# A change to a kernel

A Trainium2 kernel in raw Bass. Each change is traced through the code before it is run; then its result is given, and at the end why.

## The inputs

From the reference program:

~~~python
kernel_name = 'mk_adj_preln_d1_adj_r2_d31cf9'
_drawn_inputs = setup_inputs
def setup_inputs(seed: int=0):
    np.random.seed(seed)
    _w = jnp.asarray
    def _rec_inputs():
        import jax
        import jax.numpy as jnp
        _gk = jax.random.key(seed)
        x = 7.22e-05 + 1 * jax.random.normal(jax.random.fold_in(_gk, 1), (32, 256, 512), jnp.float32)
        _w = (1.0 + jnp.arange(256, dtype=jnp.float32)) ** (-0.5)
        _w = _w / _w.mean()
        _pij = jnp.clip(0.03125 * _w[:, None] * _w[None, :], 0.0, 1.0)
        _a = jax.random.uniform(jax.random.fold_in(_gk, 2), (32, 256, 256)) < _pij
        _a = jnp.logical_or(_a, jnp.swapaxes(_a, -1, -2))
        _a = jnp.logical_or(_a, jnp.eye(256, dtype=bool))
        _af = _a.astype(jnp.float32)
        _af = _af * jax.random.uniform(jax.random.fold_in(_gk, 3), (32, 256, 256), jnp.float32, 0.05, 4.42607)
        adj = _af
        return (x, adj)
    x, adj = _rec_inputs()
    def _L0_gnn_setup():
        import jax, jax.numpy as jnp
        import numpy as np
        NUM_HEADS = 16
        key = jax.random.key(seed)
        ks = jax.random.split(key, 7)
        B, N, D = (16, 256, 512)
        return {'x': jax.random.normal(ks[0], (B, N, D), dtype=jnp.float32), 'spatial_encoding': jax.random.normal(ks[1], (B, N, N), dtype=jnp.float32), 'edge_encoding': jax.random.normal(ks[2], (B, N, N), dtype=jnp.float32), 'Wq': jax.random.normal(ks[3], (D, D), dtype=jnp.float32) * D ** (-0.5), 'Wk': jax.random.normal(ks[4], (D, D), dtype=jnp.float32) * D ** (-0.5), 'Wv': jax.random.normal(ks[5], (D, D), dtype=jnp.float32) * D ** (-0.5), 'Wo': jax.random.normal(ks[6], (D, D), dtype=jnp.float32) * D ** (-0.5)}
    _L0_gnn_all = _L0_gnn_setup()
    _L0_gnn_in = {k: v for k, v in _L0_gnn_all.items() if k in ('Wq', 'Wk', 'Wv', 'Wo')}
    del _L0_gnn_all
    return {'x': x, 'adj': adj, 'L0_gnn_Wq': _L0_gnn_in['Wq'], 'L0_gnn_Wk': _L0_gnn_in['Wk'], 'L0_gnn_Wv': _L0_gnn_in['Wv'], 'L0_gnn_Wo': _L0_gnn_in['Wo']}
def setup_inputs(seed=0):
    import zlib
    import numpy as np
    out = dict(_drawn_inputs(seed))
    spreads = {}
    factors = {'L0_gnn_Wq': 2.92, 'L0_gnn_Wk': 2.868}
    for name, (base, spread) in spreads.items():
        noise = np.random.default_rng([zlib.crc32(name.encode()), seed]).standard_normal(out[name].shape)
        drawn = base * np.exp(spread * noise) if base else spread * noise
        out[name] = jnp.asarray(drawn.astype(out[name].dtype))
    for name, factor in factors.items():
        out[name] = (out[name] * factor).astype(out[name].dtype)
    return out
~~~

## The kernel

This version passes the check below. Parts that the changes do not touch are left out, as marked.

~~~python
from contextlib import ExitStack
import concourse.bass as bass
from concourse import mybir
ALU = mybir.AluOpType
ACT = mybir.ActivationFunctionType
AX_X = mybir.AxisListType.X
F32 = mybir.dt.float32
F32R = mybir.dt.float32r
F16 = mybir.dt.float16
I32 = mybir.dt.int32
P = 128
HEADS = 16
EPS = 1e-5
GREATEST = 3.4e38
EXPONENT = 0x7F800000
LEAST_SCALE = 2.0 ** -100
W_TOP, H_TOP = 2.0 ** 14, 2.0 ** 9
PRODUCTS = {"qk": 24, "v": 12, "y": 12, "h": 4, "o": 4}
JOBS = {
    0: [("qk", 3, 0, 0, 12)],
    1: [("qk", 3, 0, 12, 24), ("v", 2, 0, 0, 2)],
    2: [("v", 2, 0, 2, 12), ("v", 3, 0, 0, 3)],
    3: [("v", 3, 0, 3, 12), ("o", 1, -1, 0, 4)],
    4: [("h", 0, 1, 0, 4), ("y", 0, -1, 0, 6)],
    5: [("y", 0, -1, 6, 9), ("h", 1, 1, 0, 4), ("y", 0, -1, 9, 12)],
    6: [("qk", 0, 1, 0, 12)],
    7: [("qk", 0, 1, 12, 24)],
    8: [("qk", 1, 1, 0, 12)],
    9: [("qk", 1, 1, 12, 24)],
    10: [("qk", 2, 1, 0, 12)],
    11: [("qk", 2, 1, 12, 24)],
    12: [("y", 1, -1, 0, 6)],
    13: [("y", 1, -1, 6, 12), ("o", 0, 0, 0, 4)],
    14: [("v", 0, 1, 0, 12)],
    15: [("v", 1, 1, 0, 12)],
}
ORDER = [j[:2] for hh in range(HEADS) for j in JOBS[hh] if j[3] == 0]
BANK = {job: i % 2 for i, job in enumerate(ORDER)}
LAST_JOBS = {15: [("y", 0, 0, 0, 6), ("y", 1, 0, 0, 6)]}
PER_BATCH = {"h": 2, "qk": 4, "v": 4, "o": 2, "y": 2}
AHEAD = 3
SCORE_BANK = [hh % 3 for hh in range(HEADS - 1)] + [1]
def bank_before(hh):
    return next(n for n in range(1, HEADS) if SCORE_BANK[hh - n] == SCORE_BANK[hh])
def jobs_at(hh, first, last):
    here = [j for j in JOBS[hh] if not (first and j[2] < 0) and not (last and j[2] > 0)]
    return here + (LAST_JOBS.get(hh, []) if last else [])
def ended_before(hh, first, last):
    if hh:
        return [j[:3] for j in jobs_at(hh - 1, first, last)
                if j[4] == PRODUCTS[j[0]]]
    return [(kind, n, d - 1) for kind, n, d, _, end in JOBS[HEADS - 1]
            if end == PRODUCTS[kind] and not (first and d < 1)]
def attention_block(nc, x, adj, wq, wk, wv, wo_t, out):
    B, N, D = x.shape
    NT = N // P
    KT = D // P
    HD = D // HEADS
    G = P // HD
    HALF = D // 2
    HH = HEADS // 2
    VW = 2 * HD + 2
    ONES, LOW = HD, HD + 1
    FREE = 3 * HD
    PAIRS = HEADS // 2
    UNTOP = 1.0 / (W_TOP * H_TOP)
    HALF_SCALE = 0.5 * float(D) ** -0.5
    STACKED = 16 * 3
# ... lines 69 to 72 left out
    with ExitStack() as ctx:
        def sb(name, shape, dt=F32):
            return ctx.enter_context(nc.sbuf_tensor(name, shape, dt))
        def psum(name):
            return ctx.enter_context(nc.psum_tensor(name, [P, 512], F32))
        def sem(name):
            return ctx.enter_context(nc.semaphore(name))
        WQ, WK, WV = range(3)
# ... lines 81 to 84 left out
        TURNS = [(WQ, 0), (WK, 0), (WV, 0), (WV, 1), (WQ, 1), (WK, 1)]
        x_in = sb("x_in", [P, NT, D])
        x_res = sb("x_res", [P, NT, D])
        h = sb("h", [P, NT, D])
        y = sb("y", [P, NT, D])
        hT_hi = sb("hT_hi", [P, KT, N], F16)
        hT_lo = sb("hT_lo", [P, KT, N], F16)
        qk_parts = sb("qk_parts", [P, 2, 4, 2, N], F32R)
        qk_stack = sb("qk_stack", [3 * HD, 2, G, 2, 2, N], F32R)
        v_parts = sb("v_parts", [P, NT, HEADS, VW], F16)
# ... lines 95 to 97 left out
        BOUND = N // 4
# ... lines 99 to 110 left out
        EXTENT, SCALE, UNSCALE = range(3)
# ... lines 112 to 116 left out
        minus_mean = sb("minus_mean", [P, NT])
        minus_half = sb("minus_half", [P, NT])
        rstd = sb("rstd", [P, NT])
        ident = sb("ident", [P, P])
# ... lines 121 to 136 left out
        stats_done, moments = sem("stats_done"), sem("moments")
        mean_turned, eps_added = sem("mean_turned"), sem("eps_added")
        rstd_ready, h_ready = sem("rstd_ready"), sem("h_ready")
        ended = {k: sem(f"ended_{k}") for k in PER_BATCH}
        high = {k: sem(f"high_{k}") for k in PER_BATCH if k != "y"}
        taken = {k: sem(f"taken_{k}") for k in PER_BATCH}
        o_scaled = sem("o_scaled")
# ... lines 144 to 154 left out
        block = ctx.enter_context(nc.Block())
        def settled(engine, name):
            engine.sem_inc(went_on[name], 1)
        def weight_waits(engine, i, half):
            engine.wait_ge(w_split, TURNS.index((i, half)) + 1)
        def bank(kind, n, b):
            if isinstance(b, int) and (kind, n, b) == ("h", 1, 0):
                return 1 - BANK[kind, n]
            if isinstance(b, int) and (kind, n, b) == ("o", 1, B - 1):
                return 2
            return BANK[kind, n]
        def count(kind, n, b):
            return b * PER_BATCH[kind] + (n + 1)
        def head_no(b, hh):
            return b * HEADS + hh
# ... lines 170 to 172 left out
        def _(sp):
            def stack(half, b, first):
                sp.wait_ge(taken["qk"], count("qk", 2 * half + 1, b))
                settled(sp, "sp")
                if not first:
                    sp.wait_ge(scores_ready, head_no(b, 0) + (HH * (half + 1) - HEADS))
                    settled(sp, "sp")
                for j in range(G):
                    for r, pair in enumerate((slice(1, 3), slice(0, 3, 2), slice(1, 4, 2))):
                        sp.dma_start(qk_stack[HD * r:HD * (r + 1), half, j, :, :, :].bitcast(F32),
                                     qk_parts[HD * j:HD * (j + 1), half, pair, :, :].bitcast(F32)
                                     ).then_inc(stacked[j], 16)
            def load_tokens(b):
                sp.wait_ge(h_ready, b)
                settled(sp, "sp")
                sp.dma_start(x_in[:, :, :], x_d[b]).then_inc(x_loaded, 16)
            sp.dma_start(x_in[:, :, :], x_d[0]).then_inc(x_loaded, 16)
            w_d = [w.rearrange("(c p) k -> p c k", p=P) for w in (wq, wk, wv)]
            for i, half in TURNS:
                sp.dma_start(w_in[i][:, 2 * half:2 * half + 2, :], w_d[i][:, 2 * half:2 * half + 2, :]
                             ).then_inc(w_loaded[i][half], 16)
            sp.dma_start(adj_in[:, :, :], adj_d[0]).then_inc(adj_loaded, 16)
            for half in range(2):
                sp.dma_start(wo_in[half][:, :, :],
                             wo_t.rearrange("(k p) n -> p k n", p=P)[:, 2 * half:2 * half + 2, :]
                             ).then_inc(wo_loaded[half], 16)
            sp.dma_start(x_res[:, :, :], x_d[0]).then_inc(res_loaded, 16)
            load_tokens(1)
            stack(0, 0, True)
            def body(b, first, last):
                if not last:
                    sp.wait_ge(adj_copied, b + 1)
                    settled(sp, "sp")
                    sp.dma_start(adj_in[:, :, :], adj_d[b + 1]).then_inc(adj_loaded, 16)
                stack(1, b, first)
                if not (last or isinstance(b, int) and b + 2 == B):
                    load_tokens(b + 2)
                if not first:
                    store(b - 1, 0)
                if not last:
                    stack(0, b + 1, False)
                if not first:
                    store(b - 1, 1)
                    sp.dma_start(x_res[:, :, :], x_d[b]).then_inc(res_loaded, 16)
            def store(b, t):
                sp.wait_ge(y_ready, b * NT + (t + 1))
                settled(sp, "sp")
                sp.dma_start(out_d[b, :, t, :], y[:, t, :]).then_inc(stored[t], 16)
            body(0, True, False)
            with sp.Fori(1, B - 2) as b:
# ... lines 223 to 230 left out
        def _(pe):
            last_in = {}
            def begin(kind, n, d, b):
                i = bank(kind, n, b + d)
                if i in last_in:
                    was, m, e = last_in[i]
                    pe.wait_ge(taken[was], count(was, m, b + e))
                last_in[i] = (kind, n, d)
            def product(dst, lhs, rhs, start, stop):
                terms = [(k, a, c) for k in range(KT) for a, c in ((0, 0), (0, 1), (1, 0))]
                for i in range(max(start, 0), min(stop, len(terms))):
                    k, a, c = terms[i]
                    end = nc.tensor.matmul(dst, lhs[a](k), rhs[c](k), start=i == 0, stop=i == len(terms) - 1)
                return end
            hT = (hT_hi, hT_lo)
            oT = (oT_hi, oT_lo)
            def job(kind, n, d, start, stop, b):
                ps = job_ps[bank(kind, n, b + d)]
                if start == 0:
                    begin(kind, n, d, b)
                if kind == "h":
                    if n == 0 and start == 0:
                        pe.wait_ge(h_ready, b + (d + 1))
                    for k, t in [divmod(i, NT) for i in range(start, stop)]:
                        end = nc.tensor.transpose(ps[:, k * N + t * P:k * N + (t + 1) * P],
                                                  h[:, t, (2 * n + k) * P:(2 * n + k + 1) * P], ident[:, :])
                elif kind == "qk":
                    half = PRODUCTS["qk"] // 2
                    if n == 0 and start == 0:
                        pe.wait_ge(taken["h"], count("h", 0, b + d))
                    if n == 0 and start <= half // 2 < stop:
                        pe.wait_ge(taken["h"], count("h", 1, b + d))
                    for i, w in enumerate((WQ, WK)):
                        if start < (i + 1) * half and stop > i * half:
                            end = product(ps[:, i * N:(i + 1) * N],
                                          [lambda k, w=m: w[:, k, n * P:(n + 1) * P] for m in (w_hi[w], w_lo[w])],
                                          [lambda k, v=v: v[:, k, :] for v in hT], start - i * half, stop - i * half)
                elif kind == "v":
                    t, half = n % NT, n // NT
                    end = product(ps[:, 0:HALF], [lambda k, v=v: v[:, k, t * P:(t + 1) * P] for v in hT],
                                  [lambda k, w=w: w[:, k, half * HALF:(half + 1) * HALF] for w in (w_hi[WV], w_lo[WV])],
                                  start, stop)
                elif kind == "o":
                    if start == 0:
                        pe.wait_ge(o_ready, (b + d) * PAIRS + 4 * (n + 1))
                    for k, t in [divmod(i, NT) for i in range(start, stop)]:
                        end = nc.tensor.transpose(ps[:, k * N + t * P:k * N + (t + 1) * P],
                                                  o[:, t, (2 * n + k) * P:(2 * n + k + 1) * P], ident[:, :])
                else:
                    half = PRODUCTS["y"] // 2
                    if n == 0 and start == 0:
                        pe.wait_ge(taken["o"], count("o", 0, b + d))
                    if n == 0 and start <= half < stop:
                        pe.wait_ge(taken["o"], count("o", 1, b + d))
                    end = product(ps[:, :], [lambda k, v=v: v[:, k, n * P:(n + 1) * P] for v in oT],
                                  [lambda k, w=w: w[:, k, :] for w in (wo_hi, wo_lo)], start, stop)
                if stop == PRODUCTS[kind]:
                    end.then_inc(ended[kind], 1)
# ... lines 289 to 323 left out
            def turn(i, half):
                at = TURNS.index((i, half))
                pe.wait_ge(w_scaled, at + 1)
                if at >= 3:
                    pe.wait_ge(w_split, at - 2)
                for k in range(KT):
                    for t in range(2):
                        col = (k % 2) * HALF + t * P
                        end = nc.tensor.transpose(turn_ps[at % 3][k // 2][:, col:col + P],
                                                  w_in[i][:, 2 * half + t, k * P:(k + 1) * P], ident[:, :])
                end.then_inc(w_turned, 1)
            pe.wait_ge(constants, 3)
            for n in range(2):
                job("h", n, 0, 0, 4, 0)
            turn(WQ, 0)
            turn(WK, 0)
            weight_waits(pe, WQ, 0)
            job("qk", 0, 0, 0, 12, 0)
            weight_waits(pe, WK, 0)
            job("qk", 0, 0, 12, 24, 0)
            job("qk", 1, 0, 0, 24, 0)
# ... lines 345 to 347 left out
            turn(WK, 1)
            weight_waits(pe, WV, 0)
            job("v", 0, 0, 0, 12, 0)
            weight_waits(pe, WK, 1)
# ... lines 352 to 355 left out
            def body(b, first, last):
                for hh in range(HEADS):
                    transpose_probs(b, hh, first and hh < 2)
                    if hh + AHEAD < HEADS:
                        scores(b, hh + AHEAD)
                    elif not last:
                        scores(b + 1, hh + AHEAD - HEADS)
                    for was in range(hh - 2, hh) if hh % 2 == 0 else ():
                        if was >= 0:
                            values(b, was, first and was < 2)
                        elif not first:
                            values(b - 1, HEADS + was, False)
                    for kind, n, d, start, stop in jobs_at(hh, first, last):
                        job(kind, n, d, start, stop, b)
                for i, (kind, n, d) in last_in.items():
                    last_in[i] = (kind, n, d - 1)
# ... lines 372 to 382 left out
        def _(act):
            def scale_weight(i, half):
                act.wait_ge(w_scales, TURNS.index((i, half)) + 1)
                for k in range(2 * half, 2 * half + 2):
                    end = nc.scalar.activation(w_in[i][:, k, :], w_in[i][:, k, :], ACT.Copy,
                                               scale=w_scale[:, i, UNSCALE, k:k + 1])
                end.then_inc(w_scaled, 1)
            def high_weight(i, half):
                at = TURNS.index((i, half))
                act.wait_ge(w_turned, at + 1)
                for j in range(2):
                    end = nc.scalar.activation(w_hi[i][:, 2 * j:2 * j + 2, half * HALF:(half + 1) * HALF],
                                               turn_ps[at % 3][j][:, :].rearrange("p (k n) -> p k n", k=2), ACT.Copy)
                end.then_inc(w_high, 1)
            def high_out_weight(half):
                act.wait_ge(o_scaled, half + 1)
                nc.scalar.activation(wo_hi[:, 2 * half:2 * half + 2, :], wo_in[half][:, :, :],
                                     ACT.Copy).then_inc(wo_high, 1)
            def take(kind, n, b, early=False):
                ps = job_ps[bank(kind, n, b)]
                if kind == "y" and not (isinstance(b, int) and b == 0):
                    act.wait_ge(stored[n], b * 16)
                act.wait_ge(ended[kind], count(kind, n, b))
                if kind == "h":
                    nc.scalar.activation(hT_hi[:, 2 * n:2 * n + 2, :], ps[:, :].rearrange("p (k n) -> p k n", k=2),
                                         ACT.Relu).then_inc(high["h"], 1)
                elif kind == "qk":
                    nc.scalar.activation(qk_parts[:, n // 2, 1, n % 2, :], ps[:, 0:N], ACT.Copy,
                                         scale=q_scale[:, n:n + 1])
                    nc.scalar.activation(qk_parts[:, n // 2, 2, n % 2, :], ps[:, N:2 * N], ACT.Copy,
                                         scale=UNTOP).then_inc(high["qk"], 1)
                elif kind == "v":
                    t, half = n % NT, n // NT
                    if not early:
                        act.wait_ge(pv_done, head_no(b, 0) + (HH * (half + 1) - HEADS))
                    nc.scalar.activation(v_parts[:, t, half * HH:(half + 1) * HH, 0:HD],
                                         ps[:, 0:HALF].rearrange("p (h d) -> p h d", d=HD), ACT.Copy,
                                         scale=UNTOP).then_inc(high["v"], 1)
                elif kind == "o":
                    nc.scalar.activation(oT_hi[:, 2 * n:2 * n + 2, :], ps[:, :].rearrange("p (k n) -> p k n", k=2),
                                         ACT.Copy).then_inc(high["o"], 1)
                else:
                    nc.scalar.activation(y[:, n, :], ps[:, :], ACT.Copy).then_inc(taken["y"], 1)
            def copy_outputs(b, pair, early):
                act.wait_ge(pv_done, head_no(b, 2 * pair + 2))
                if not early:
                    act.wait_ge(o_ready, b * PAIRS + (pair - 1))
                nc.scalar.activation(o_raw[pair % 2][:, :, :],
                                     o_ps[:, :].rearrange("p (q c) -> p q c", c=P)[:, :, 0:LOW + HD],
                                     ACT.Copy).then_inc(o_copied, 1)
            def exponentials(b, hh, early):
                act.wait_ge(shifted, head_no(b, hh) + 1)
                if not early:
                    act.wait_ge(pT_ready, head_no(b, hh) - 1)
                for t in range(NT):
                    end = nc.scalar.activation(probs[hh % 2][:, t, :], minus[hh // 2 % 2][:, hh % 2, t, :], ACT.Exp,
                                               bias=bounds[:, hh // 2 % 4, 2 * (hh % 2) + t, BOUND:BOUND + 1],
                                               scale=-1.0)
                end.then_inc(exp_done, 1)
            def high_probs(b, hh, early):
                act.wait_ge(pT_ready, head_no(b, hh) + 1)
                if not early:
                    act.wait_ge(pv_done, head_no(b, hh) - 3)
                nc.scalar.activation(pT_hi[hh % 4][:, :, :], pT_ps[hh % 2][:, :].rearrange("p (m n) -> p m n", m=NT),
                                     ACT.Copy).then_inc(pT_high, 1)
            def copy_adj(b):
                act.wait_ge(adj_loaded, (b + 1) * 16)
                if not (isinstance(b, int) and b == 0):
                    act.wait_ge(shifted, head_no(b, 0))
                nc.scalar.activation(adj_now[:, :, :], adj_in[:, :, :], ACT.Copy).then_inc(adj_copied, 1)
            scale_weight(WQ, 0)
            scale_weight(WK, 0)
            for n in range(2):
                take("h", n, 0)
            high_weight(WQ, 0)
            high_weight(WK, 0)
            scale_weight(WV, 0)
            scale_weight(WV, 1)
            act.wait_ge(q_scales, 1)
            for n in range(2):
                take("qk", n, 0, True)
# ... lines 464 to 471 left out
            high_out_weight(0)
            act.wait_ge(q_scales, 2)
            take("qk", 2, 0, True)
            high_out_weight(1)
            exponentials(0, 0, True)
            def body(b, first, last):
                for hh in range(HEADS):
                    if hh % 2:
                        if hh > 1:
                            copy_outputs(b, hh // 2 - 1, first and hh < 7)
                        elif not first:
                            copy_outputs(b - 1, PAIRS - 1, False)
                    if hh + 1 < HEADS:
                        exponentials(b, hh + 1, first and hh + 1 < 2)
                    elif not last:
                        exponentials(b + 1, 0, False)
                    for kind, n, d in ended_before(hh, first, last):
                        take(kind, n, b + d, first and (kind, d) in (("v", 0), ("qk", 0)))
                    if hh == HEADS - 3 and not last:
                        copy_adj(b + 1)
                    high_probs(b, hh, first and hh < 4)
            body(0, True, False)
            with act.Fori(1, B - 1) as b:
                body(b, False, False)
            body(B - 1, False, True)
            copy_outputs(B - 1, PAIRS - 1, False)
            take("o", 1, B - 1)
            for n in range(NT):
                take("y", n, B - 1)
        @block.vector
        def _(dve):
            def moments_of(b):
                dve.wait_ge(x_loaded, (b + 1) * 16)
                for t in range(NT):
                    end = nc.vector.bn_stats(stats[:, t, :], x_in[:, t, :])
                end.then_inc(stats_done, 1)
                dve.wait_ge(stats_done, b + 1)
                settled(dve, "dve")
                for t in range(NT):
                    end = nc.vector.bn_aggr(mean_var[:, t, :], stats[:, t, :])
                end.then_inc(moments, 1)
            def weight_scales(i, half):
                part = slice(2 * half, 2 * half + 2)
                at = 3 * TURNS.index((i, half))
                dve.wait_ge(w_loaded[i][half], 16)
                nc.vector.tensor_reduce(w_scale[:, i, EXTENT, part], w_in[i][:, part, :], AX_X, ALU.max,
                                        apply_absolute_value=True).then_inc(w_extent, 1)
                dve.wait_ge(w_extent, at + 1)
                nc.vector.tensor_scalar(w_scale[:, i, EXTENT, part], w_scale[:, i, EXTENT, part], LEAST_SCALE,
                                        1.0 / W_TOP, ALU.max, ALU.mult).then_inc(w_extent, 1)
                dve.wait_ge(w_extent, at + 2)
                nc.vector.tensor_scalar(w_scale[:, i, SCALE, part].bitcast(I32),
                                        w_scale[:, i, EXTENT, part].bitcast(I32),
                                        EXPONENT, None, ALU.bitwise_and).then_inc(w_extent, 1)
                dve.wait_ge(w_extent, at + 3)
                nc.vector.reciprocal(w_scale[:, i, UNSCALE, part], w_scale[:, i, SCALE, part]).then_inc(w_scales, 1)
# ... lines 528 to 533 left out
            def low_weight(i, half):
                at = TURNS.index((i, half))
                dve.wait_ge(w_high, at + 1)
                for j in range(2):
                    cols = slice(half * HALF, (half + 1) * HALF)
                    end = nc.vector.tensor_tensor(
                        w_lo[i][:, 2 * j:2 * j + 2, cols],
                        turn_ps[at % 3][j][:, :].rearrange("p (k n) -> p k n", k=2),
                        w_hi[i][:, 2 * j:2 * j + 2, cols], ALU.subtract)
                end.then_inc(w_split, 1)
            def take(kind, n, b):
                if kind == "y":
                    return
                ps = job_ps[bank(kind, n, b)]
                dve.wait_ge(high[kind], count(kind, n, b))
                if kind == "h":
                    nc.vector.scalar_tensor_tensor(hT_lo[:, 2 * n:2 * n + 2, :].rearrange("p k n -> p (k n)"),
                                                   ps[:, :], 0.0,
                                                   hT_hi[:, 2 * n:2 * n + 2, :].rearrange("p k n -> p (k n)"),
                                                   ALU.max, ALU.subtract).then_inc(taken["h"], 1)
                elif kind == "qk":
                    parts = qk_parts[:, n // 2, :, n % 2, :]
                    nc.vector.scalar_tensor_tensor(parts[:, 0, :], ps[:, 0:N], q_scale[:, n:n + 1],
                                                   parts[:, 1, :].bitcast(F32), ALU.mult, ALU.subtract)
                    nc.vector.scalar_tensor_tensor(parts[:, 3, :], ps[:, N:2 * N], UNTOP,
                                                   parts[:, 2, :].bitcast(F32),
                                                   ALU.mult, ALU.subtract).then_inc(taken["qk"], 1)
                elif kind == "v":
                    t, half = n % NT, n // NT
                    part = v_parts[:, t, half * HH:(half + 1) * HH, :]
                    nc.vector.scalar_tensor_tensor(part[:, :, LOW:LOW + HD],
                                                   ps[:, 0:HALF].rearrange("p (h d) -> p h d", d=HD), UNTOP,
                                                   part[:, :, 0:HD], ALU.mult, ALU.subtract).then_inc(taken["v"], 1)
                elif kind == "o":
                    nc.vector.tensor_tensor(oT_lo[:, 2 * n:2 * n + 2, :], ps[:, :].rearrange("p (k n) -> p k n", k=2),
                                            oT_hi[:, 2 * n:2 * n + 2, :].bitcast(F32), ALU.subtract).then_inc(taken["o"], 1)
            def shift(b, hh, early):
                pair = hh // 2
                if hh % 2 == 0 and not early:
                    dve.wait_ge(folded1, b * PAIRS + (pair - 1))
                    dve.wait_ge(exp_done, head_no(b, hh) - 2)
                if hh == 0:
                    dve.wait_ge(adj_copied, b + 1)
                dve.wait_ge(scores_ready, head_no(b, hh) + 1)
                settled(dve, "dve")
                for t in range(NT):
                    end = nc.vector.tensor_tensor_reduce(
                        out=minus[pair % 2][:, hh % 2, t, :], in0=s_ps[SCORE_BANK[hh]][:, t * N:(t + 1) * N],
                        in1=adj_now[:, t, :], scale=-2.0, scalar=GREATEST, op0=ALU.add, op1=ALU.min,
                        accum_out=bounds[:, pair % 4, 2 * (hh % 2) + t, BOUND:BOUND + 1])
                end.then_inc(shifted, 1)
            def low_probs(b, hh, early):
                dve.wait_ge(pT_high, head_no(b, hh) + 1)
                nc.vector.tensor_tensor(pT_lo[hh % 4][:, :, :], pT_ps[hh % 2][:, :].rearrange("p (m n) -> p m n", m=NT),
                                        pT_hi[hh % 4][:, :, :], ALU.subtract).then_inc(pT_split, 1)
            def any_nonzero(b, pair):
                dve.wait_ge(folded2, b * PAIRS + (pair + 1))
                nc.vector.tensor_reduce(some[pair % 2][:, :], bounds[:, pair % 4, :, :], AX_X, ALU.max,
                                        apply_absolute_value=True).then_inc(some_ready, 1)
                dve.wait_ge(o_copied, b * PAIRS + (pair + 1))
                nc.vector.reciprocal(o_sums[:, :, FREE], o_sums[:, :, ONES]).then_inc(rcp_ready, 1)
            def factors(b, pair, early):
                dve.wait_ge(some_ready, b * PAIRS + (pair + 1))
                dve.wait_ge(rcp_ready, b * PAIRS + (pair + 1))
                if not early:
                    dve.wait_ge(o_ready, b * PAIRS + (pair - 1))
                nc.vector.scalar_tensor_tensor(factor[pair % 2][:, :], some[pair % 2][:, :], 0.0,
                                               o_sums[:, :, FREE], ALU.not_equal, ALU.mult).then_inc(factor_ready, 1)
            moments_of(0)
            weight_scales(WQ, 0)
            weight_scales(WK, 0)
            for n in range(2):
                take("h", n, 0)
            low_weight(WQ, 0)
            low_weight(WK, 0)
            dve.wait_ge(w_scales, 2)
            query_scales(0)
            weight_scales(WV, 0)
# ... lines 612 to 617 left out
            weight_scales(WK, 1)
            dve.wait_ge(w_scales, 6)
            query_scales(1)
            low_weight(WQ, 1)
            low_weight(WK, 1)
            take("v", 0, 0)
            take("qk", 2, 0)
            for hh in range(2):
                shift(0, hh, True)
            def body(b, first, last):
                for hh in range(HEADS):
                    if hh + 2 < HEADS:
                        shift(b, hh + 2, first and hh + 2 < 4)
                    elif not last:
                        shift(b + 1, hh + 2 - HEADS, False)
                    pair = None
                    if hh % 2 and not (first and hh == 1):
                        pair = (b, hh // 2 - 1) if hh > 1 else (b - 1, PAIRS - 1)
                        any_nonzero(*pair)
                    for kind, n, d in ended_before(hh, first, last):
                        take(kind, n, b + d)
                    if pair:
                        factors(*pair, first and hh < 6)
                    low_probs(b, hh, first and hh < 2)
                    if not last and hh == 0:
                        moments_of(b + 1)
            body(0, True, False)
            with dve.Fori(1, B - 1) as b:
                body(b, False, False)
            body(B - 1, False, True)
            any_nonzero(B - 1, PAIRS - 1)
            factors(B - 1, PAIRS - 1, False)
            take("o", 1, B - 1)
        @block.gpsimd
        def _(pool):
            nc.gpsimd.memset(ident[:, :], 0.0).then_inc(ident_zero, 1)
            pool.wait_ge(ident_zero, 1)
            nc.gpsimd.affine_select(out=ident[:, :], in_=ident[:, :], compare_op=ALU.not_equal, fill=1.0, base=0,
                                    pattern=[[-1, P]], channel_multiplier=1).then_inc(constants, 1)
            nc.gpsimd.memset(minus_half[:, :], -0.5).then_inc(constants, 1)
            nc.gpsimd.memset(v_parts[:, :, :, ONES:LOW], 1.0).then_inc(constants, 1)
            def normalise(b, first):
                pool.wait_ge(moments, b + 1)
                settled(pool, "pool")
                nc.gpsimd.tensor_scalar(minus_mean[:, :], mean_var[:, :, 0], -1.0, None, ALU.mult
                                        ).then_inc(mean_turned, 1)
                nc.gpsimd.tensor_scalar(var_eps[:, :], mean_var[:, :, 1], EPS, H_TOP ** -2, ALU.add,
                                        ALU.mult).then_inc(eps_added, 1)
                pool.wait_ge(eps_added, b + 1)
                nc.gpsimd.tensor_tensor(rstd[:, :], var_eps[:, :], minus_half[:, :], ALU.pow).then_inc(rstd_ready, 1)
                pool.wait_ge(rstd_ready, b + 1)
                pool.wait_ge(mean_turned, b + 1)
                if not first:
                    pool.wait_ge(ended["h"], b * 2)
                settled(pool, "pool")
                for t in range(NT):
                    end = nc.gpsimd.tensor_scalar(h[:, t, :], x_in[:, t, :], minus_mean[:, t:t + 1], rstd[:, t:t + 1],
                                                  ALU.add, ALU.mult)
                end.then_inc(h_ready, 1)
            def divide(b, pair):
                pool.wait_ge(factor_ready, b * PAIRS + (pair + 1))
                nc.gpsimd.tensor_tensor(o_raw[pair % 2][:, :, 0:HD], o_raw[pair % 2][:, :, 0:HD],
                                        o_raw[pair % 2][:, :, LOW:LOW + HD], ALU.add).then_inc(o_added, 1)
                pool.wait_ge(o_added, b * PAIRS + (pair + 1))
                col = 2 * pair * HD
                nc.gpsimd.tensor_tensor(
                    o[:, :, col:col + 2 * HD].rearrange("p t (h d) -> p h t d", h=2),
                    o_raw[pair % 2][:, :, 0:HD].rearrange("p (h t) d -> p h t d", h=2),
                    factor[pair % 2][:, :].rearrange("p (h t) -> p h t", h=2).unsqueeze(3).to_broadcast([P, 2, NT, HD]),
                    ALU.mult).then_inc(o_ready, 1)
            def residual(b, t):
                if t == 0:
                    pool.wait_ge(res_loaded, (b + 1) * 16)
                pool.wait_ge(taken["y"], count("y", t, b))
                nc.gpsimd.tensor_tensor(y[:, t, :], y[:, t, :], x_res[:, t, :], ALU.add).then_inc(y_ready, 1)
# ... lines 693 to 709 left out
            for half in range(2):
                pool.wait_ge(wo_loaded[half], 16)
                pool.wait_ge(w_scales, TURNS.index((WV, half)) + 1)
                for k in range(2):
                    row = wo_in[half][:, k, :]
# ... lines 715 to 717 left out
            for half in range(2):
                low_out_weight(half)
            pool.wait_ge(wo_split, 2)
            fold(0, 0, True)
            def body(b, first, last):
                for hh in range(HEADS):
                    if hh % 2 == 1:
                        if hh + 2 < HEADS:
                            fold(b, hh // 2 + 1, first and hh // 2 + 1 < 2)
                        elif not last:
                            fold(b + 1, 0, False)
                        if hh > 1:
                            divide(b, hh // 2 - 1)
                        elif not first:
                            divide(b - 1, PAIRS - 1)
                    if not last and hh == 1:
                        normalise(b + 1, False)
                    for kind, n, d in ended_before(hh, first, last):
                        if kind == "y":
                            residual(b + d, n)
            body(0, True, False)
            with pool.Fori(1, B - 1) as b:
                body(b, False, False)
            body(B - 1, False, True)
            divide(B - 1, PAIRS - 1)
            for t in range(NT):
                residual(B - 1, t)
_OUT = (32, 256, 512)
def kernel(x, adj, L0_gnn_Wq, L0_gnn_Wk, L0_gnn_Wv, L0_gnn_Wo):
# ... lines 747 to 759 left out
    args = [nc.dram_tensor(name, a.shape, mybir.dt.from_np(a.dtype), kind="ExternalInput").ap()
            for name, a in laid_out.items()]
    out = nc.dram_tensor("out", _OUT, mybir.dt.float32, kind="ExternalOutput").ap()
# ... lines 763 to 766 left out
~~~

## The check

Each version is built for the chip and then run in the instruction-level simulator with its race detector on. The run must end, and the outputs must be finite and agree with the reference within bounds. A version can fail by a data race, a semaphore race, a deadlock, NaN or inf, wrong values, a read of memory that it has not written, or a refusal by the build. The simulator fills memory that was never written with NaN and refuses most reads of bytes that still belong to an earlier tile.

## Change 1, to the kernel above

~~~diff
--- before.py
+++ after.py
@@ -15,29 +15,29 @@
 EXPONENT = 0x7F800000
 LEAST_SCALE = 2.0 ** -100
 W_TOP, H_TOP = 2.0 ** 14, 2.0 ** 9
-PRODUCTS = {"qk": 24, "v": 12, "y": 12, "h": 4, "o": 4}
+PRODUCTS = {"qk": 24, "v": 12, "y": 12, "o": 4}
 JOBS = {
-    0: [("qk", 3, 0, 0, 12)],
-    1: [("qk", 3, 0, 12, 24), ("v", 2, 0, 0, 2)],
+    0: [("qk", 3, 0, 0, 13)],
+    1: [("qk", 3, 0, 13, 24), ("v", 2, 0, 0, 2)],
     2: [("v", 2, 0, 2, 12), ("v", 3, 0, 0, 3)],
     3: [("v", 3, 0, 3, 12), ("o", 1, -1, 0, 4)],
-    4: [("h", 0, 1, 0, 4), ("y", 0, -1, 0, 6)],
-    5: [("y", 0, -1, 6, 9), ("h", 1, 1, 0, 4), ("y", 0, -1, 9, 12)],
-    6: [("qk", 0, 1, 0, 12)],
-    7: [("qk", 0, 1, 12, 24)],
-    8: [("qk", 1, 1, 0, 12)],
-    9: [("qk", 1, 1, 12, 24)],
-    10: [("qk", 2, 1, 0, 12)],
-    11: [("qk", 2, 1, 12, 24)],
-    12: [("y", 1, -1, 0, 6)],
-    13: [("y", 1, -1, 6, 12), ("o", 0, 0, 0, 4)],
+    4: [("y", 0, -1, 0, 6)],
+    5: [("y", 0, -1, 6, 12)],
+    6: [("qk", 0, 1, 0, 13)],
+    7: [("qk", 0, 1, 13, 24), ("qk", 1, 1, 0, 2)],
+    8: [("qk", 1, 1, 2, 15)],
+    9: [("qk", 1, 1, 15, 24), ("qk", 2, 1, 0, 4)],
+    10: [("qk", 2, 1, 4, 16)],
+    11: [("qk", 2, 1, 16, 24), ("y", 1, -1, 0, 2)],
+    12: [("y", 1, -1, 2, 8)],
+    13: [("y", 1, -1, 8, 12), ("o", 0, 0, 0, 4)],
     14: [("v", 0, 1, 0, 12)],
     15: [("v", 1, 1, 0, 12)],
 }
 ORDER = [j[:2] for hh in range(HEADS) for j in JOBS[hh] if j[3] == 0]
 BANK = {job: i % 2 for i, job in enumerate(ORDER)}
 LAST_JOBS = {15: [("y", 0, 0, 0, 6), ("y", 1, 0, 0, 6)]}
-PER_BATCH = {"h": 2, "qk": 4, "v": 4, "o": 2, "y": 2}
+PER_BATCH = {"qk": 4, "v": 4, "o": 2, "y": 2}
 AHEAD = 3
 SCORE_BANK = [hh % 3 for hh in range(HEADS - 1)] + [1]
 def bank_before(hh):
@@ -87,8 +87,8 @@
         x_res = sb("x_res", [P, NT, D])
         h = sb("h", [P, NT, D])
         y = sb("y", [P, NT, D])
-        hT_hi = sb("hT_hi", [P, KT, N], F16)
-        hT_lo = sb("hT_lo", [P, KT, N], F16)
+        h_parts = sb("h_parts", [P, NT, 2, D], F16)
+        hT = sb("hT", [P, NT, 2 * KT, P], F16)
         qk_parts = sb("qk_parts", [P, 2, 4, 2, N], F32R)
         qk_stack = sb("qk_stack", [3 * HD, 2, G, 2, 2, N], F32R)
         v_parts = sb("v_parts", [P, NT, HEADS, VW], F16)
@@ -137,6 +137,8 @@
         stats_done, moments = sem("stats_done"), sem("moments")
         mean_turned, eps_added = sem("mean_turned"), sem("eps_added")
         rstd_ready, h_ready = sem("rstd_ready"), sem("h_ready")
+        h_high, h_split = sem("h_high"), sem("h_split")
+        h_turned = [sem(f"h_turned{t}") for t in range(NT)]
         ended = {k: sem(f"ended_{k}") for k in PER_BATCH}
         high = {k: sem(f"high_{k}") for k in PER_BATCH if k != "y"}
         taken = {k: sem(f"taken_{k}") for k in PER_BATCH}
@@ -158,8 +160,6 @@
         def weight_waits(engine, i, half):
             engine.wait_ge(w_split, TURNS.index((i, half)) + 1)
         def bank(kind, n, b):
-            if isinstance(b, int) and (kind, n, b) == ("h", 1, 0):
-                return 1 - BANK[kind, n]
             if isinstance(b, int) and (kind, n, b) == ("o", 1, B - 1):
                 return 2
             return BANK[kind, n]
@@ -187,10 +187,21 @@
                 settled(sp, "sp")
                 sp.dma_start(x_in[:, :, :], x_d[b]).then_inc(x_loaded, 16)
             sp.dma_start(x_in[:, :, :], x_d[0]).then_inc(x_loaded, 16)
+            def turn_tokens(b, t, first):
+                sp.wait_ge(h_split, b + 1)
+                settled(sp, "sp")
+                if not first:
+                    sp.wait_ge(ended["v"], count("v", 2 + t, b - 1))
+                    settled(sp, "sp")
+                sp.dma_start_transpose(hT[:, t, :, :], h_parts[:, t, :, :].rearrange("p a d -> p (a d)")
+                                       ).then_inc(h_turned[t], 16)
             w_d = [w.rearrange("(c p) k -> p c k", p=P) for w in (wq, wk, wv)]
             for i, half in TURNS:
                 sp.dma_start(w_in[i][:, 2 * half:2 * half + 2, :], w_d[i][:, 2 * half:2 * half + 2, :]
                              ).then_inc(w_loaded[i][half], 16)
+                if (i, half) == (WV, 0):
+                    for t in range(NT):
+                        turn_tokens(0, t, True)
             sp.dma_start(adj_in[:, :, :], adj_d[0]).then_inc(adj_loaded, 16)
             for half in range(2):
                 sp.dma_start(wo_in[half][:, :, :],
@@ -205,8 +216,11 @@
                     settled(sp, "sp")
                     sp.dma_start(adj_in[:, :, :], adj_d[b + 1]).then_inc(adj_loaded, 16)
                 stack(1, b, first)
-                if not (last or isinstance(b, int) and b + 2 == B):
-                    load_tokens(b + 2)
+                if not last:
+                    turn_tokens(b + 1, 0, False)
+                    if not (isinstance(b, int) and b + 2 == B):
+                        load_tokens(b + 2)
+                    turn_tokens(b + 1, 1, False)
                 if not first:
                     store(b - 1, 0)
                 if not last:
@@ -242,32 +256,25 @@
                     k, a, c = terms[i]
                     end = nc.tensor.matmul(dst, lhs[a](k), rhs[c](k), start=i == 0, stop=i == len(terms) - 1)
                 return end
-            hT = (hT_hi, hT_lo)
             oT = (oT_hi, oT_lo)
             def job(kind, n, d, start, stop, b):
                 ps = job_ps[bank(kind, n, b + d)]
                 if start == 0:
                     begin(kind, n, d, b)
-                if kind == "h":
-                    if n == 0 and start == 0:
-                        pe.wait_ge(h_ready, b + (d + 1))
-                    for k, t in [divmod(i, NT) for i in range(start, stop)]:
-                        end = nc.tensor.transpose(ps[:, k * N + t * P:k * N + (t + 1) * P],
-                                                  h[:, t, (2 * n + k) * P:(2 * n + k + 1) * P], ident[:, :])
-                elif kind == "qk":
+                if kind == "qk":
                     half = PRODUCTS["qk"] // 2
                     if n == 0 and start == 0:
-                        pe.wait_ge(taken["h"], count("h", 0, b + d))
-                    if n == 0 and start <= half // 2 < stop:
-                        pe.wait_ge(taken["h"], count("h", 1, b + d))
+                        for turned in h_turned:
+                            pe.wait_ge(turned, (b + (d + 1)) * 16)
                     for i, w in enumerate((WQ, WK)):
                         if start < (i + 1) * half and stop > i * half:
-                            end = product(ps[:, i * N:(i + 1) * N],
+                            end = product(ps[:, i * N:(i + 1) * N].rearrange("p (t n) -> p t n", t=NT),
                                           [lambda k, w=m: w[:, k, n * P:(n + 1) * P] for m in (w_hi[w], w_lo[w])],
-                                          [lambda k, v=v: v[:, k, :] for v in hT], start - i * half, stop - i * half)
+                                          [lambda k, a=a: hT[:, :, a * KT + k, :] for a in range(2)],
+                                          start - i * half, stop - i * half)
                 elif kind == "v":
                     t, half = n % NT, n // NT
-                    end = product(ps[:, 0:HALF], [lambda k, v=v: v[:, k, t * P:(t + 1) * P] for v in hT],
+                    end = product(ps[:, 0:HALF], [lambda k, a=a: hT[:, t, a * KT + k, :] for a in range(2)],
                                   [lambda k, w=w: w[:, k, half * HALF:(half + 1) * HALF] for w in (w_hi[WV], w_lo[WV])],
                                   start, stop)
                 elif kind == "o":
@@ -333,8 +340,6 @@
                                                   w_in[i][:, 2 * half + t, k * P:(k + 1) * P], ident[:, :])
                 end.then_inc(w_turned, 1)
             pe.wait_ge(constants, 3)
-            for n in range(2):
-                job("h", n, 0, 0, 4, 0)
             turn(WQ, 0)
             turn(WK, 0)
             weight_waits(pe, WQ, 0)
@@ -403,10 +408,7 @@
                 if kind == "y" and not (isinstance(b, int) and b == 0):
                     act.wait_ge(stored[n], b * 16)
                 act.wait_ge(ended[kind], count(kind, n, b))
-                if kind == "h":
-                    nc.scalar.activation(hT_hi[:, 2 * n:2 * n + 2, :], ps[:, :].rearrange("p (k n) -> p k n", k=2),
-                                         ACT.Relu).then_inc(high["h"], 1)
-                elif kind == "qk":
+                if kind == "qk":
                     nc.scalar.activation(qk_parts[:, n // 2, 1, n % 2, :], ps[:, 0:N], ACT.Copy,
                                          scale=q_scale[:, n:n + 1])
                     nc.scalar.activation(qk_parts[:, n // 2, 2, n % 2, :], ps[:, N:2 * N], ACT.Copy,
@@ -423,6 +425,14 @@
                                          ACT.Copy).then_inc(high["o"], 1)
                 else:
                     nc.scalar.activation(y[:, n, :], ps[:, :], ACT.Copy).then_inc(taken["y"], 1)
+            def split_tokens(b, first):
+                act.wait_ge(h_ready, b + 1)
+                if not first:
+                    for turned in h_turned:
+                        act.wait_ge(turned, b * 16)
+                for t in range(NT):
+                    end = nc.scalar.activation(h_parts[:, t, 0, :], h[:, t, :], ACT.Copy, scale=rstd[:, t:t + 1])
+                end.then_inc(h_high, 1)
             def copy_outputs(b, pair, early):
                 act.wait_ge(pv_done, head_no(b, 2 * pair + 2))
                 if not early:
@@ -452,8 +462,7 @@
                 nc.scalar.activation(adj_now[:, :, :], adj_in[:, :, :], ACT.Copy).then_inc(adj_copied, 1)
             scale_weight(WQ, 0)
             scale_weight(WK, 0)
-            for n in range(2):
-                take("h", n, 0)
+            split_tokens(0, True)
             high_weight(WQ, 0)
             high_weight(WK, 0)
             scale_weight(WV, 0)
@@ -474,7 +483,7 @@
             take("qk", 2, 0, True)
             high_out_weight(1)
             exponentials(0, 0, True)
-            def body(b, first, last):
+            def body(b, first, nearly, last):
                 for hh in range(HEADS):
                     if hh % 2:
                         if hh > 1:
@@ -487,13 +496,18 @@
                         exponentials(b + 1, 0, False)
                     for kind, n, d in ended_before(hh, first, last):
                         take(kind, n, b + d, first and (kind, d) in (("v", 0), ("qk", 0)))
+                    if first and hh == 3:
+                        split_tokens(1, False)
+                    if not (nearly or last) and hh == 10:
+                        split_tokens(b + 2, False)
                     if hh == HEADS - 3 and not last:
                         copy_adj(b + 1)
                     high_probs(b, hh, first and hh < 4)
-            body(0, True, False)
-            with act.Fori(1, B - 1) as b:
-                body(b, False, False)
-            body(B - 1, False, True)
+            body(0, True, False, False)
+            with act.Fori(1, B - 2) as b:
+                body(b, False, False, False)
+            body(B - 2, False, True, False)
+            body(B - 1, False, False, True)
             copy_outputs(B - 1, PAIRS - 1, False)
             take("o", 1, B - 1)
             for n in range(NT):
@@ -546,12 +560,7 @@
                     return
                 ps = job_ps[bank(kind, n, b)]
                 dve.wait_ge(high[kind], count(kind, n, b))
-                if kind == "h":
-                    nc.vector.scalar_tensor_tensor(hT_lo[:, 2 * n:2 * n + 2, :].rearrange("p k n -> p (k n)"),
-                                                   ps[:, :], 0.0,
-                                                   hT_hi[:, 2 * n:2 * n + 2, :].rearrange("p k n -> p (k n)"),
-                                                   ALU.max, ALU.subtract).then_inc(taken["h"], 1)
-                elif kind == "qk":
+                if kind == "qk":
                     parts = qk_parts[:, n // 2, :, n % 2, :]
                     nc.vector.scalar_tensor_tensor(parts[:, 0, :], ps[:, 0:N], q_scale[:, n:n + 1],
                                                    parts[:, 1, :].bitcast(F32), ALU.mult, ALU.subtract)
@@ -567,6 +576,12 @@
                 elif kind == "o":
                     nc.vector.tensor_tensor(oT_lo[:, 2 * n:2 * n + 2, :], ps[:, :].rearrange("p (k n) -> p k n", k=2),
                                             oT_hi[:, 2 * n:2 * n + 2, :].bitcast(F32), ALU.subtract).then_inc(taken["o"], 1)
+            def low_tokens(b):
+                dve.wait_ge(h_high, b + 1)
+                for t in range(NT):
+                    end = nc.vector.scalar_tensor_tensor(h_parts[:, t, 1, :], h[:, t, :], rstd[:, t:t + 1],
+                                                         h_parts[:, t, 0, :], ALU.mult, ALU.subtract)
+                end.then_inc(h_split, 1)
             def shift(b, hh, early):
                 pair = hh // 2
                 if hh % 2 == 0 and not early:
@@ -602,8 +617,7 @@
             moments_of(0)
             weight_scales(WQ, 0)
             weight_scales(WK, 0)
-            for n in range(2):
-                take("h", n, 0)
+            low_tokens(0)
             low_weight(WQ, 0)
             low_weight(WK, 0)
             dve.wait_ge(w_scales, 2)
@@ -624,7 +638,7 @@
             take("qk", 2, 0)
             for hh in range(2):
                 shift(0, hh, True)
-            def body(b, first, last):
+            def body(b, first, nearly, last):
                 for hh in range(HEADS):
                     if hh + 2 < HEADS:
                         shift(b, hh + 2, first and hh + 2 < 4)
@@ -639,12 +653,19 @@
                     if pair:
                         factors(*pair, first and hh < 6)
                     low_probs(b, hh, first and hh < 2)
-                    if not last and hh == 0:
-                        moments_of(b + 1)
-            body(0, True, False)
-            with dve.Fori(1, B - 1) as b:
-                body(b, False, False)
-            body(B - 1, False, True)
+                    if first and hh == 0:
+                        moments_of(1)
+                    if first and hh == 3:
+                        low_tokens(1)
+                    if not (nearly or last) and hh == 6:
+                        moments_of(b + 2)
+                    if not (nearly or last) and hh == 10:
+                        low_tokens(b + 2)
+            body(0, True, False, False)
+            with dve.Fori(1, B - 2) as b:
+                body(b, False, False, False)
+            body(B - 2, False, True, False)
+            body(B - 1, False, False, True)
             any_nonzero(B - 1, PAIRS - 1)
             factors(B - 1, PAIRS - 1, False)
             take("o", 1, B - 1)
@@ -668,11 +689,11 @@
                 pool.wait_ge(rstd_ready, b + 1)
                 pool.wait_ge(mean_turned, b + 1)
                 if not first:
-                    pool.wait_ge(ended["h"], b * 2)
+                    pool.wait_ge(h_split, b)
                 settled(pool, "pool")
                 for t in range(NT):
-                    end = nc.gpsimd.tensor_scalar(h[:, t, :], x_in[:, t, :], minus_mean[:, t:t + 1], rstd[:, t:t + 1],
-                                                  ALU.add, ALU.mult)
+                    end = nc.gpsimd.tensor_scalar(h[:, t, :], x_in[:, t, :], minus_mean[:, t:t + 1], 0.0,
+                                                  ALU.add, ALU.max)
                 end.then_inc(h_ready, 1)
             def divide(b, pair):
                 pool.wait_ge(factor_ready, b * PAIRS + (pair + 1))
@@ -719,7 +740,7 @@
                 low_out_weight(half)
             pool.wait_ge(wo_split, 2)
             fold(0, 0, True)
-            def body(b, first, last):
+            def body(b, first, nearly, last):
                 for hh in range(HEADS):
                     if hh % 2 == 1:
                         if hh + 2 < HEADS:
@@ -730,15 +751,18 @@
                             divide(b, hh // 2 - 1)
                         elif not first:
                             divide(b - 1, PAIRS - 1)
-                    if not last and hh == 1:
-                        normalise(b + 1, False)
+                    if first and hh == 1:
+                        normalise(1, False)
+                    if not (nearly or last) and hh == 7:
+                        normalise(b + 2, False)
                     for kind, n, d in ended_before(hh, first, last):
                         if kind == "y":
                             residual(b + d, n)
-            body(0, True, False)
-            with pool.Fori(1, B - 1) as b:
-                body(b, False, False)
-            body(B - 1, False, True)
+            body(0, True, False, False)
+            with pool.Fori(1, B - 2) as b:
+                body(b, False, False, False)
+            body(B - 2, False, True, False)
+            body(B - 1, False, False, True)
             divide(B - 1, PAIRS - 1)
             for t in range(NT):
                 residual(B - 1, t)
~~~

### Trace

1. Hunks in order.
- `PRODUCTS`, `JOBS`, `PER_BATCH` lose kind "h"; the qk, y products are cut at new points; `ORDER` and `BANK` are derived from them.
- `hT_hi`, `hT_lo` go; `h_parts` [P,2,2,512] and `hT` [P,2,8,128], both F16, come.
- Semaphores `h_high`, `h_split`, `h_turned[0..1]` are new.
- `bank` loses its h case.
- SP: `turn_tokens`, a DMA transpose, in the preamble and in the body.
- PE: h jobs go; qk and v read `hT`; qk 0 waits `h_turned`.
- ACT: `split_tokens`; DVE: `low_tokens`, and `moments_of` moves; Pool: `normalise` moves, waits `h_split`, and drops `rstd` from its last op.

2. Space: the removed pair held 2·4·256·2 = 4096 bytes per partition. The new pair holds 4096 + 4096. Growth is 4096 bytes; the total cannot be formed, since declarations are left out.

3. Is the transpose legal? Source is [128, 1024] of F16, destination SBUF, issued from SP. The Trainium skill's DMA page asks for HWDGE, a 2-byte dtype, partitions in multiples of 16 and 32-byte alignment; the dtype, engine and partition count fit. Block j of the 1024 columns is a·4+k, which matches `hT[:, t, a * KT + k, :]`. Both transposes come from the one SP stream, so the two-stream corruption does not arise from the printed lines.

4. Operands of the products: `hT[:, :, a * KT + k, :]` is [128, 2, 128] and dst is `rearrange("p (t n) -> p t n")`, 256 fp32 columns at either half of a 512-column bank. Shapes agree. In v, the stationary slice is [128, 128]. `ACT.Copy` with a [P,1] scale is a form already used for `w_in`.

5. Who fills `hT` before its first read? `low_tokens(0)` raises `h_split` to 1; SP waits `h_split, b + 1` = 1, and qk 0 waits both `h_turned` at 16. DVE reaches `low_tokens(0)` after weight scales of WQ,0 and WK,0, whose loads SP issues before the transposes. No cycle at the start.

6. Can `hT` be overwritten while read? `turn_tokens(b+1, t)` waits `ended["v"]` at `count("v", 2 + t, b)` = 4b+3+t. The v 2 job is the last reader of t=0, v 3 of t=1, and qk 3 precedes both on PE, where matmuls complete in program order. The waits cover it for b=0 (3, 4) and b=30 (123, 124).

7. `h_parts`: `split_tokens(b+2)` waits `h_turned` at (b+2)·16, the transposes of batch b+1. The low half follows `h_high`. `h`: `normalise(b)` waits `h_split, b`, hence both readers of batch b-1. These reuses close.

8. `rstd` is now read by ACT and DVE, yet Pool rewrites it before the `h_split` wait. Does anything order it? `normalise(b+2)` first waits `moments` at b+3, set by DVE after `low_tokens(b+1)` in its FIFO queue; that DVE op waited `h_high`, covering ACT. In body 0, `moments_of(1)` follows `low_tokens(0)` and `moments_of(2)` at hh 6 follows `low_tokens(1)` at hh 3. Ordered by the queue and `moments`.

9. Progress of the token chain in body 0: DVE hh 0 gives moments 2; Pool hh 1 gives h_ready 2; ACT hh 3 gives h_high 2; DVE hh 3 gives h_split 2. DVE's `low_probs(0,3)` precedes `low_tokens(1)` and needs ACT's `high_probs` behind `split_tokens(1)`; that split needs only h_ready 2 and h_turned 16. SP then turns t=0 and loads x(2), serving DVE hh 6, Pool hh 7, ACT and DVE hh 10. A middle trip b=5 shifts the same chain; the trips end with batch 31 made in b=29. No cycle.

10. Next the banks. New `ORDER`, entries with start 0: qk3 (0), v2 (1), v3 (2), o1 (3), y0 (4), qk0 (5), qk1 (6), qk2 (7), y1 (8), o0 (9), v0 (10), v1 (11). `BANK` is i % 2: y0 is 0 and y1 is 0. In the old order h0 stood at 4, y0 at 5, h1 at 6 and y1 at 10, so y0 had bank 1 and y1 bank 0. The other kinds keep their parity.

11. Steady batches: y0 ends at hh 5 and y1 starts at hh 11, with qk1 in bank 0 between; `begin` waits for finished takers. The cycle of 12 is even, so wrapping to qk3 is fine.

12. Do both y jobs ever stand open together? `LAST_JOBS = {15: [("y", 0, 0, 0, 6), ("y", 1, 0, 0, 6)]}` is unchanged. In body 31 at hh 15, v1 is dropped by `last and j[2] > 0`. `job("y",0,0,0,6,31)` runs six of twelve products in bank 0 and sets `last_in[0] = ("y", 0, 0)`. Its stop of 6 is not 12, so `ended["y"]` is not raised.

13. `job("y",1,0,0,6,31)` has start 0 and calls `begin`. `bank("y",1,31)` is 0, so PE executes `pe.wait_ge(taken["y"], count("y", 0, 31))`, that is 63. Two increments for each of batches 0 to 30 give 62. The 63rd comes only from ACT's `take("y", 0, 31)` after the body, which waits `ended["y"]` at 63. That needs products 6 to 12 of y 0, which can only be issued on PE after this wait: the unseen tail (372-382) stands behind it in program order. PE waits for ACT and ACT for PE.

14. Could an earlier fault win? Nothing printed races in the token path; left-out lines cannot raise `taken["y"]` for an unfinished y 0. The sharpest remaining doubts are the unseen SBUF total and the transpose form at build. The certain fault is the last batch's cycle on every schedule: expect a hang at PE's wait for 63.

Verdict before the run: it deadlocks (chance of passing: 3 in 100).

### Result

The version deadlocked.

~~~text
DeadlockException: Deadlock detected!
simulate(): machine quiescent with 20 timeline(s) still parked — deadlock:
  Core 0: ACT waits for PE, PE waits for ACT.
  The program has branches, so an instruction said to be still to come may never run.
  Core 0: ACT is stuck at I-2848 (EventSemaphore, just before kernel.py:440): pv_done (Sem155) is 510 and must be >= 512. PE I-1974 (Matmult, kernel.py:329) would add 1, but comes 
~~~

## Trying a fix

Steps 10 to 13 hold the fault. The message's ACT wait for `pv_done` 512 is `copy_outputs` of batch 31; at 510 the last two heads' `values` are missing, which likely stand in PE's unprinted tail, behind its wait for `taken["y"]` 63. The two open y jobs need different banks.

~~~diff
--- before.py
+++ after.py
@@ -161,4 +161,6 @@
             engine.wait_ge(w_split, TURNS.index((i, half)) + 1)
         def bank(kind, n, b):
+            if isinstance(b, int) and (kind, n, b) == ("y", 0, B - 1):
+                return 1 - BANK[kind, n]
             if isinstance(b, int) and (kind, n, b) == ("o", 1, B - 1):
                 return 2
~~~

In body 31, y 0 takes bank 1 after `taken["o"]` 63 and y 1 takes bank 0 after `taken["y"]` 62; both counts come from takers at hh 14. PE and ACT share `bank`, and o 1 keeps bank 2. No space is added. The run already reached the last batch, so the token chain makes progress; wrong values or a race reported only at the end remain the risk. Chance of passing: 90 in 100.

The patched version passed the check.

The run confirms that separating the two open y jobs removes the deadlock; the race detector and the value comparison passed as well, though the patched version was not run on a chip. The patch cures the fault. It moves one job of the last batch to the other bank and gives up nothing of the change: y 0 starts after `taken["o"]` 63, which it awaited anyway. Flipping y 1 of that batch in `bank` would be another place to mend. That the last two heads' `values` stand in PE's tail remains a guess at left-out lines, as the try marks with "likely".

## Why change 1 failed

The deciding rule is the code's own: `begin` makes a job that opens a bank wait until the bank's previous job is taken, so two jobs left half issued need different banks. Before the change, the two "h" entries in `JOBS` set the parity: y 0 stood in bank 1 and y 1 in bank 0, which let `LAST_JOBS` open both. A chip would hang too (not run): the Trainium skill's page on debugging hangs lists unsatisfiable semaphore waits as a cause.

The trace in hindsight. The forecast of a deadlock was right. Step 13 decided it, resting on the bank recount of step 10 and the open pair of step 12. Step 13 describes ACT's later obstacle, `ended["y"]`; the message shows ACT held earlier, in `copy_outputs`, behind the same wait on PE. The step touched the left-out tail, but its argument needs only that the rest of y 0 lies behind the wait in PE order. The failing version reached simulation, so the build accepted the space and the transpose form doubted in step 14. The patched version keeps the token path of steps 5 to 9 and passes in the simulator.

To carry over. When jobs are removed from a list whose positions assign PSUM banks, recompute every bank and check every special schedule, such as that of the last batch, for a job that begins in the bank of a job still half issued.
